# A change to a kernel

A Trainium2 kernel in raw Bass. Each change is traced through the code before it is run; then its result is given, and at the end why.

## The inputs

The reference program's inputs, by name, type and shape:

~~~text
L0_attn_x: float32 [4, 1024, 128]
L0_attn_w_q: float32 [128, 128]
L0_attn_w_k: float32 [128, 128]
L0_attn_w_v: float32 [128, 128]
L0_ffn_wg: float32 [128, 8]
L0_ffn_W: float32 [8, 128, 128]
L0_ffn_b: float32 [8, 128]
L1_attn_Wu: float32 [128, 128]
L1_attn_bu: float32 [128]
L1_attn_Wv: float32 [128, 128]
L1_attn_bv: float32 [128]
L1_attn_W1: float32 [64, 64]
L1_attn_b1: float32 [64]
L1_attn_W2: float32 [64, 64]
L1_attn_b2: float32 [64]
L1_attn_W3: float32 [64, 128]
L1_attn_b3: float32 [128]
L1_attn_Wo: float32 [128, 128]
L1_attn_bo: float32 [128]
L1_ffn_Wg: float32 [128, 8]
L1_ffn_W1: float32 [8, 128, 256]
L1_ffn_b1: float32 [8, 256]
L1_ffn_W2: float32 [8, 256, 128]
L1_ffn_b2: float32 [8, 128]
~~~

## The kernel

This version passes the check below. Parts that the changes do not touch are left out, as marked.

~~~python
from contextlib import ExitStack
import numpy as np
import concourse.bass as bass
from concourse import mybir
F32 = mybir.dt.float32
BF16 = mybir.dt.bfloat16
I32 = mybir.dt.int32
ALU = mybir.AluOpType
ACT = mybir.ActivationFunctionType
X = mybir.AxisListType.X
P = 128
D = 128
B, L = 4, 1024
T = B * L
NT = T // P
# ... lines 16 to 139 left out
PAIRS1 = TILES1 // 2
# ... lines 141 to 172 left out
        vu = [("vu", k) for k in range(len(VU_ORDER))]
        return (vu[:5] + [("t", 2 * B - 2), ("t", 2 * B - 1)] + vu[5:8] + [("g", B - 1)] + vu[8:12] + [("rc", 2)] + vu[12:]
                + [("fw", c) for c in range(NC)])
    if FORWARD_AT[1] <= r < FORWARD_AT[1] + NC // 2:
        return [("fw", NC + 2 * (r - FORWARD_AT[1]) + u) for u in range(2)]
    for h in range(HALF):
        at = INVERSE_AT[h]
        if at <= r < at + NC // 2:
            return [("inv", NC * h + 2 * (r - at) + u) for u in range(2)]
        k = r - BACK_AT[h]
        if 0 <= k <= 4:
            return ([("yt", 4 * h + k)] if k < 4 else []) + ([("wo", 4 * h + k - 1)] if k else [])
    return []
def two_layer_kernel(nc, x_in, cst_in, rope_in, fw_in, iv_in, pe_in, wqk_in, wvg_in, w0_in, b0_in,
                     fsmall_in, wv_in, wu_in, wg1_in, bvuo_in, wo_in,
                      w12_in, out):
    ctx = ExitStack()
    with ctx:
        def sb(name, shape, dt=F32):
            return ctx.enter_context(nc.sbuf_tensor(name, shape, dt))
        def ps(name, shape):
            return ctx.enter_context(nc.psum_tensor(name, shape, F32))
        def sem(name):
            return ctx.enter_context(nc.semaphore(name))
        slots0 = nc.dram_tensor("slots0", (SLOTS0, ROWW), F32, kind="Internal").ap()
        slots1 = nc.dram_tensor("slots1", (SLOTS1, ROWW), F32, kind="Internal").ap()
        moe0 = nc.dram_tensor("moe0", (T, D), F32, kind="Internal").ap()
        moe1 = nc.dram_tensor("moe1", (2 * T, D), F32, kind="Internal").ap()
        xres = sb("xres", [P, NT, D])
        row = sb("row", [P, NT, ROWW])
        xT = sb("xT", [P, T])
        cst = sb("cst", [P, NCONST])
        identb = sb("identb", [P, P], BF16)
        beforeb = sb("beforeb", [P, P], BF16)
        maskb = sb("maskb", [P, P], BF16)
        onesb = sb("onesb", [P, P], BF16)
        w0 = sb("w0", [P, E, D])
        bias = sb("bias", [P, NBIAS])
        biasb = sb("biasb", [P, NBIAS], BF16)
        pickb = sb("pickb", [P, P], BF16)
        w12 = sb("w12", [P, E, W_COLS])
        ring = sb("ring", [P, W_RING * W_COLS])
        wv = sb("wv", [P, D])
        wu = sb("wu", [P, D])
        wg1 = sb("wg1", [P, E])
        wo = sb("wo", [P, D])
        mats = sb("mats", [P, NC, 4, P])
        hspec = sb("hspec", [P, NC, 2, D])
        hspec0 = sb("hspec0", [P, 2, 2, D])
        pair_w = [ring[:, 2 * n * W_COLS:2 * (n + 1) * W_COLS].rearrange("p (n h) -> p n h", h=W_COLS) for n in range(RING_PAIRS)]
        stats = sb("stats", [P, NT, 6])
        mv = sb("mv", [P, NT, 2])
        rstd = sb("rstd", [P, NT])
        veps = sb("veps", [P, NT])
        nbias = veps
        xs = sb("xs", [P, UNROLL, ROWW])
# ... lines 229 to 238 stand in the diff
        m2 = sb("m2", [P, NT])
        best = sb("best", [P, NT])
        gate0 = sb("gate0", [P, NT])
        gate1 = sb("gate1", [P, NT])
        gate2 = sb("gate2", [P, NT])
        em2 = sb("em2", [P, NT])
        slot0 = sb("slot0", [P, NT], I32)
        slot1 = sb("slot1", [P, NT], I32)
        slot2 = sb("slot2", [P, NT], I32)
        cnt_i = sb("cnt_i", [P, E], I32)
        cnt_t = sb("cnt_t", [P, E], I32)
        ntile = sb("ntile", [P, E])
        ctile = sb("ctile", [P, E])
        base = sb("base", [P, E])
        ones8 = sb("ones8", [P, E])
        ecnt = sb("ecnt", [1, TILES1H])
        expert = sb("expert", [1, TILES1], I32)
        WORK = 17408
        work = sb("work", [P, WORK])
        place = [0]
        def part(n, shape=None, **kw):
            a = work[:, place[0]:place[0] + n]
            place[0] += n
            assert place[0] <= WORK
            return a.rearrange(shape, **kw) if shape else a
        rope = part(2 * L, "p (a m) -> p a m", a=2)
        wqk = part(4 * D, "p (a e) -> p a e", a=4)
        wvg = part(VGW)
        vsb = part(NT * D, "p (i d) -> p i d", d=D)
        negmax = part(NT)
        rsum = part(NT)
        rrec = part(NT)
        y0 = part(J * D, "p (j d) -> p j d", d=D)
        qk = [part(2 * L, "p (a m) -> p a m", a=2) for _ in range(2)]
        rtmp = part(2 * 512, "p (a m) -> p a m", a=2)
        prob = [part(L) for _ in range(2)]
        pT = [part(L, "p (j q) -> p j q", q=P) for _ in range(2)]
        hx, ht, hg, pe_sb = (w12[:, :, :].rearrange("p e h -> p (e h)")[:, n * L:(n + 1) * L] for n in range(4))
        y0_groups = [y0, *(ring[:, n * J * D:(n + 1) * J * D].rearrange("p (j d) -> p j d", d=D) for n in range(2)), y0]
        fw_small = ring[:, 0:2 * FO + D + 2]
        filt_v, filt_spec = ys, hspec
        filt_pm = hx.rearrange("p (a j w) -> p a j w", a=2, w=D)
        filt_ej = ht[:, 0:4 * D].rearrange("p (s x w) -> p s x w", s=2, w=D)
        filt_uv = hg[:, 0:4 * D].rearrange("p (s a w) -> p s a w", s=2, w=D)
        f1w, f2w = fw_small[0:FO, 0:FO], fw_small[0:FO, FO:2 * FO]
        f3w = fw_small[0:FO + 1, 2 * FO:2 * FO + D]
        f1b, f2b = fw_small[0:FO, 2 * FO + D:2 * FO + D + 1], fw_small[0:FO, 2 * FO + D + 1:2 * FO + D + 2]
        place[0] = 0
        uu = part(NT * D, "p (i d) -> p i d", d=D)
        vv = [part(J * W, "p (j w) -> p j w", w=W) for _ in range(HALF)]
        spec0 = part(NC * 2 * W)
        spec = [a.rearrange("p (c a w) -> p c a w", a=2, w=W) for a in (spec0, xT[:, :])]
        yT = spec0
        moe_back = [xT[:, n * 1024:(n + 1) * 1024].rearrange("p (i k d) -> p i k d", k=2, d=D) for n in range(NT // 8)]
        moe_back_a = [row[:, HT * b:HT * (b + 1), :].rearrange("p i w -> p (i w)")[:, 0:2 * J * D]
                      .rearrange("p (i k d) -> p i k d", k=2, d=D) for b in range(2)]
# ... lines 295 to 303 left out
        S = [ps(f"psS{n}", [P, 2, 512]) for n in range(2)]
        TP = [ps(f"psT{n}", [P, 512]) for n in range(2)]
        O = [ps(f"psO{n}", [P, 512]) for n in range(2)]
        SB = [S[0][:, 0, :], S[0][:, 1, :], S[1][:, 0, :], S[1][:, 1, :]]
# ... lines 308 to 385 left out
        o_done = sem("o_done")
# ... lines 387 to 390 left out
        e_y = [sem(f"e_y{l}") for l in range(2)]
# ... lines 392 to 394 left out
        e_ha = sem("e_ha")
# ... lines 396 to 410 left out
        b_full = sem("b_full")
        b_free = sem("b_free")
        conv_done = sem("conv_done")
        yt_full = sem("yt_full")
        yt_free = sem("yt_free")
        wo_full = sem("wo_full")
        wo_done = sem("wo_done")
        back_a_loaded = [sem(f"back_a_loaded{b}") for b in range(2)]
        back_loaded = [sem(f"back_loaded{n}") for n in range(NT // 8)]
        gated2 = sem("gated2")
        sums_a = sem("sums_a")
        out_a = sem("out_a")
        out_ready = sem("out_ready")
        stored = sem("stored")
        issued = sem("issued")
        T_USES, O_USES = [], []
        for n in range(NT):
            T_USES += [("p", n, c) for c in range((n % J + 4) // 4)]
            if n == FILT_RADIX_AT - 1:
                T_USES += [("h", 0), ("h", 1)]
            if n in (FILT_DFT_AT, FILT_DFT_AT + 1):
                T_USES += [("f", 2 * (n - FILT_DFT_AT) + u) for u in range(2)]
            if n:
                O_USES.append(("o", n - 1))
            T_USES += [("x", e) for e in expert0_at(n)]
            O_USES += [("y", e) for e in expert0_at(n - 1)]
            if gates_at(n):
                g = GATES_AT.index(n)
                T_USES += [("t", 2 * g), ("t", 2 * g + 1)]
                O_USES.append(("g", g))
            if n == COUNTS_AT:
                O_USES.append(("c", 1))
        O_USES.append(("o", NT - 1))
        T_AT = {use: u for u, use in enumerate(T_USES)}
        O_AT = {use: u for u, use in enumerate(O_USES)}
        SECOND = [n for n in range(NT) if n % J >= 4]
        def t_bank(*use):
            return TP[T_AT[use] % 2]
        def o_bank(*use):
            return O[O_AT[use] % 2]
        def pt_full_at(n, c):
            return sum(use[0] == "p" for use in T_USES[:T_AT[("p", n, c)] + 1])
        def wait_emptied(eng, uses, u):
            if u < 2:
                return
            kind, n, *c = uses[u - 2]
            if kind == "p":
                eng.wait_ge(*((pt_dve, SECOND.index(n) + 1) if c[0] else (pt_act, n + 1)))
            elif kind == "c":
                eng.wait_ge(rt, routing_step(n - 1, R1_CUM))
            else:
                if kind == "t":
                    n += 2 * B
                if kind == "h":
                    n = 4 * n + 3
                eng.wait_ge({"h": filt_v_done, "x": e_xT[0], "f": fs_free, "t": tr_free, "g": lg1_done, "o": o_done, "y": e_ys[0]}[kind], n + 1)
# ... lines 467 to 477 stand in the diff
                done = {"vu": uv_taken, "t": tr_free, "g": lg1_done, "fw": x_free, "inv": b_free, "yt": yt_free, "wo": wo_done}
                eng.wait_ge(done[kind], n + 1 + (2 * B if kind == "t" else 0))
        S_USES = [("pr", 0), ("pr", 1), ("s", 0)]
        for n in range(NT):
            for b, h in projections_at(n):
                S_USES += [("pr", 4 * b + 2 * h + u) for u in range(2)]
            if n + 1 < NT:
                S_USES.append(("s", n + 1))
            if n in FILT_AT:
                S_USES.append(("f", FILT_AT.index(n)))
        LAST_S, seen = {}, {}
        for use in S_USES:
# ... lines 490 to 495 stand in the diff
            tt, stt = eng.tensor_tensor, eng.scalar_tensor_tensor
            def did(ins):
                ins.then_inc(steps, 1)
                count[0] += 1
                return count[0]
            def after(step):
                eng.wait_ge(steps, step)
            p_, m_ = pm_[:, 0], pm_[:, 1]
            if count[0]:
                after(count[0])
            s1 = did(tt(p_, v[:, 0:4], v[:, 4:8], ALU.add))
            yield
            s2 = did(tt(m_, v[:, 0:4], v[:, 4:8], ALU.subtract))
            yield
            after(s1)
            did(tt(a[:, 1], p_[:, 0:2], p_[:, 2:4], ALU.subtract))
            yield
            s4 = did(tt(uv_[:, 0], p_[:, 0:2], p_[:, 2:4], ALU.add))
            yield
            after(s2)
            did(tt(uv_[:, 1, 0], m_[:, 1], m_[:, 3], ALU.subtract))
            yield
            s8 = did(tt(uv_[:, 1, 1], m_[:, 1], m_[:, 3], ALU.add))
            yield
            after(s4)
            did(tt(a[:, 0, 0], uv_[:, 0, 0], uv_[:, 0, 1], ALU.add))
            yield
            did(tt(a[:, 0, 1], uv_[:, 0, 0], uv_[:, 0, 1], ALU.subtract))
            yield
            s11 = did(stt(ej_[:, 0], m_[:, 2:4], RC, v[:, 0:2], ALU.mult, ALU.add))
            yield
            s12 = did(stt(ej_[:, 1], p_[:, 2:4], RC, v[:, 4:6], ALU.mult, ALU.add))
            yield
            after(s8)
            did(stt(a[:, 2], uv_[:, 1], RC, m_[:, 0:3:2], ALU.mult, ALU.add))
            yield
            s10 = did(stt(a[:, 3], uv_[:, 1], -RC, m_[:, 0:3:2], ALU.mult, ALU.add))
            yield
            after(s12)
            did(stt(v[:, 0:2], m_[:, 2:4], -RC, v[:, 0:2], ALU.mult, ALU.add))
            yield
            s14 = did(stt(v[:, 4:6], p_[:, 2:4], -RC, v[:, 4:6], ALU.mult, ALU.add))
            yield
            after(s10)
            did(stt(uv_[:, 0, 0], ej_[:, 1, 1], -TAU, ej_[:, 0, 1], ALU.mult, ALU.add))
            yield
            s16 = did(stt(uv_[:, 0, 1], ej_[:, 0, 1], TAU, ej_[:, 1, 1], ALU.mult, ALU.add))
            yield
            after(s14)
            did(stt(uv_[:, 1, 0], v[:, 1], -TAU, v[:, 5], ALU.mult, ALU.subtract))
            yield
            s18 = did(stt(uv_[:, 1, 1], v[:, 5], -TAU, v[:, 1], ALU.mult, ALU.add))
            yield
            after(s16)
            did(stt(a[:, 4], uv_[:, 0], TC, ej_[:, :, 0], ALU.mult, ALU.add))
# ... lines 551 to 648 left out
        def _(pool):
# ... lines 650 to 683 left out
            def send_back(l, n, dst, bound):
# ... lines 685 to 687 left out
                pool.indirect_dma_start(
                    dst[:, :], bass.IndirectOffsetOnAxis(ap=row_slots[l][m][:, D:ROWW].bitcast(I32), axis=0),
                    ys[:, n % UNROLL, :], None, bounds_check=bound, oob_is_err=False,
# ... lines 691 to 736 left out
            for p in range(PAIRS1):
# ... lines 738 to 744 left out
        def _(act):
# ... lines 746 to 750 left out
            def take_transposes(k0):
                for u in range(2):
                    act.wait_ge(tr_full, k0 + u + 1)
                    act.activation(xT[:, 512 * ((k0 + u) % 8):512 * ((k0 + u) % 8) + 512], TP[u][:, :],
                                   ACT.Copy).then_inc(tr_free, 1)
            def take_values(g):
                take_transposes(2 * g)
                for u in range(4):
# ... lines 759 to 761 left out
                    pv = O[n % 2][:, 0:2 * VGW].rearrange("p (i w) -> p i w", w=VGW)
# ... lines 763 to 842 left out
                                   w12[:, bass.ds(e, 1), :].rearrange("p e h -> p (e h)"), ACT.Copy).then_inc(e_w, 1)
            exp_rows(0)
            for n in range(NT):
                take_pt(n)
                if n + 1 < NT:
                    exp_rows(n + 1)
                if n in FILT_AT:
                    act.wait_ge(filt_loaded, 32)
                    filter_layer(FILT_AT.index(n))
                if n - 1 in FILT_AT:
                    filter_tanh(FILT_AT.index(n - 1))
                if n == FILT_RADIX_AT - 1:
                    filter_values()
                if n in (FILT_DFT_AT, FILT_DFT_AT + 1):
                    for u in range(2):
                        filter_spectrum(2 * (n - FILT_DFT_AT) + u)
                if n == FILT_DFT_AT + 2:
                    filter_class0()
                if 0 <= n - SPLIT_AT < 2 * len(PARTS) and (n - SPLIT_AT) % 2 == 0:
                    split_bias((n - SPLIT_AT) // 2)
                for g, part in NORM_AT.get(n, []):
                    norm_rows(g, part)
                if gates_at(n):
                    g = GATES_AT.index(n)
                    for u in (2 * g, 2 * g + 1):
                        take_transposed(u, t_bank("t", u))
                    take_gates(g, o_bank("g", g))
                if n == COUNTS_AT - 1:
                    routing_exp(0)
                if n == COUNTS_AT:
                    second_exp(0)
                for e in expert0_at(n):
                    act.wait_ge(e_t[0], e + 1)
                    if e >= 2:
                        act.wait_ge(e_y[0], e - 1)
                    act.activation(xsT0[e % 2], t_bank("x", e)[:, :], ACT.Copy).then_inc(e_xT[0], 1)
            def take_projection(u):
                act.wait_ge(uvg_full, u + 1)
                if u == 8:
                    act.wait_ge(y0_used, NT)
                unit = VU_ORDER[u]
                q = unit % 8
                b, j = divmod(4 * q, J)
                o = vv[b // 2][:, j:j + 4, (b % 2) * D:(b % 2 + 1) * D] if unit < 8 else uu[:, 4 * q:4 * q + 4, :]
                act.activation(o, c_bank("vu", u).rearrange("p (t d) -> p t d", d=D), ACT.Copy).then_inc(uv_taken, 1)
            def take_inverse(v):
                act.wait_ge(b_full, v + 1)
                act.activation(spec[v // NC][:, v % NC, :, :].rearrange("p a w -> p (a w)"),
                               c_bank("inv", v), ACT.Copy).then_inc(b_free, 1)
            def take_y(q):
                act.wait_ge(yt_full, q + 1)
                act.activation(yT[:, 512 * q:512 * q + 512], c_bank("yt", q), ACT.Copy).then_inc(yt_free, 1)
            def take_rows(p):
                act.wait_ge(e_t[1], p + 1)
                if p >= 2:
                    act.wait_ge(e_h, p - 1)
# ... lines 899 to 913 stand in the diff
                        take_projection(k)
                    if kind == "t":
                        take_transposed(k, c_bank("t", k))
                    if kind == "g":
                        take_gates(k, c_bank("g", k))
                        routing_exp(1)
                    if kind == "rc":
                        second_exp(1)
                    if kind == "inv":
# ... lines 923 to 932 stand in the diff
                    i = HT + 4 * m + t
                    last = act.activation(moe_back[m][:, t, 1, :], moe_back[m][:, t, 1, :], ACT.Copy,
                                          scale=gate2[:, i:i + 1])
                last.then_inc(gated2, 1)
        @block.tensor
        def _(pe):
            def mm(o, lhsT, rhs, start=True, stop=True):
                return pe.matmul(o, lhsT, rhs, start=start, stop=stop)
            def transpose_tokens(k):
                for u in range(2):
                    n = 2 * k + u
                    if n >= 2:
                        pe.wait_ge(tr_free, n - 1)
                    for q in range(4):
                        i = 4 * (n % 8) + q
                        pe.wait_ge(xn_done, NT * (k // B) + i + 1)
                        last = pe.transpose(TP[u][:, q * P:(q + 1) * P], row[:, i, 0:D], ident)
                    last.then_inc(tr_full, 1)
            def values_and_gates(g):
                for u in range(4):
                    n = 4 * g + u
                    pe.wait_ge(tr_free, 2 * g + u // 2 + 1)
                    if n >= 2:
                        pe.wait_ge(vg_free, n - 1)
                    for q in range(2):
                        i = 2 * n + q
                        last = mm(O[n % 2][:, q * VGW:(q + 1) * VGW], xT[:, i * P:(i + 1) * P], wvg)
                    last.then_inc(vg_full, 1)
            def routing_counts(k, bank):
                half = k - 1 if k else None
                pe.wait_ge(rt, routing_step(half, R1_OH) if k else R0_OH)
                n = E * (HT if k else NT)
                mm(bank[:, 0:n], beforeb[:, :], one_hots(half))
                mm(bank[:, n:2 * n], onesb[:, :], one_hots(half)).then_inc(rt_mm, 1)
            def filter_layer(k):
                if k:
                    pe.wait_ge(f_dve, 2 * k)
                if k < 2:
                    wait_scores_bank(("f", k))
                    for h in range(2):
                        r = (pe_sb[0:FO, :], hg[0:FO, :])[k][:, 512 * h:512 * h + 512]
                        last = mm(S[0][0:FO, h, :], (f1w, f2w)[k], r)
                else:
                    pe.wait_ge(twos_done, 1)
                    for j in range(J):
                        if j % 4 == 0:
                            wait_emptied(pe, T_USES, T_AT[("h", j // 4)])
                        last = mm(t_bank("h", j // 4)[:, (j % 4) * P:(j % 4) * P + P], hg[0:FO + 1, j * P:(j + 1) * P], f3w)
                last.then_inc(f_full, 1)
            def dft(o, a, c, s):
                for n in range(2):
                    mm(o[n], mats[:, c, 2 * n, :], a[:, 0, :], stop=False)
                    last = mm(o[n], mats[:, c, 2 * n + 1, :], a[:, 1, :], start=False)
                last.then_inc(s, 1) if s else None
            def filter_spectrum(u):
                pe.wait_ge(fw_loaded, 16)
# ... lines 989 to 993 left out
            def project(b, h):
                for u in (2 * h, 2 * h + 1):
# ... lines 996 to 998 left out
                    for a in range(2):
                        last = mm(slot[:, a, :], wqk[:, 2 * (u % 2) + a, :],
                                  xT[:, b * L + 512 * (u // 2):b * L + 512 * (u // 2) + 512])
                    last.then_inc(pr_full, 1)
            def scores(n):
# ... lines 1004 to 1007 left out
                for c in range((i + 4) // 4):
                    w = min(512, (i + 1) * P - 512 * c)
                    diagonal = c == i // 4
                    last = mm(S[n % 2][:, c, 0:w], q, qk[b % 2][:, 1, 512 * c:512 * c + w], stop=not diagonal)
                    if diagonal:
                        last = mm(S[n % 2][:, c, w - P:w], identb[:, :], maskb[:, :], start=False)
                last.then_inc(s_full, 1)
            def wait_scores_bank(use):
                before = LAST_S[use]
                if before is not None:
                    kind, n = before
                    pe.wait_ge(*{"pr": (rope_mul, 2 * n + 2), "s": (exp_done, n + 1), "f": (f_act, 3 * n + 1)}[kind])
# ... lines 1020 to 1028 left out
            def weigh_values(n):
# ... lines 1030 to 1032 left out
                for j in range(i + 1):
                    if j == 4:
                        pe.wait_ge(pt_dve, SECOND.index(n) + 1)
                    last = mm(o_bank("o", n)[:, 0:D], pT[n % 2][:, j, :], vsb[:, b * J + j, :], start=j == 0, stop=j == i)
# ... lines 1037 to 1042 left out
            def gates(g, bank):
                pe.wait_ge(l1_w_loaded, 16 * N_L1W)
                for i in range(J * g, J * g + J):
                    pe.wait_ge(tr_free, 2 * B + i // 4 + 1)
                    last = mm(bank[:, (i % J) * E:(i % J) * E + E], xT[:, i * P:(i + 1) * P], wg1[:, :])
# ... lines 1048 to 1055 left out
            def expert0_out(e):
# ... lines 1057 to 1059 left out
                for t in range(GROUP):
                    last = mm(o_bank("y", e)[:, t * D:(t + 1) * D], xsT0[e % 2][:, t * P:(t + 1) * P], w0[:, e, :])
                last.then_inc(e_y[0], 1)
# ... lines 1063 to 1074 left out
            routing_counts(0, O[0])
# ... lines 1076 to 1106 left out
                    routing_counts(1, o_bank("c", 1))
            weigh_values(NT - 1)
            def bias_of_four_tiles(o, at):
                mm(o.rearrange("p (t d) -> p t d", d=D), pickb[0:96, :],
                   biasb[0:96, at:at + D].unsqueeze(1).to_broadcast([96, 4, D]), stop=False)
            def project_vu(u):
                wait_c_emptied(pe, "vu", u)
                unit = VU_ORDER[u]
                o = c_bank("vu", u)
                bias_of_four_tiles(o, (BV_AT, BU_AT)[unit // 8])
                for t in range(4):
                    i = 4 * (unit % 8) + t
                    last = mm(o[:, t * D:(t + 1) * D], xT[:, i * P:(i + 1) * P], (wv, wu)[unit // 8][:, :], start=False, stop=t == 3)
                last.then_inc(uvg_full, 1)
            pe.wait_ge(exp_done, NT)
            pe.wait_ge(split_done, len(PARTS))
            pe.wait_ge(pick_done, 4)
            def forward(u):
                if u % NC == 0:
                    pe.wait_ge(rad, RAD_F * (u // NC + 1))
                pe.wait_ge(*((mats_loaded[u % NC], 32) if u >= NC else (fw_loaded, 16)))
                wait_c_emptied(pe, "fw", u)
                o = c_bank("fw", u)
                dft([o[:, 0:W], o[:, W:2 * W]], spec[u // NC][:, u % NC, :, :], u % NC, x_full)
            def inverse(v):
                hf, c = divmod(v, NC)
                pe.wait_ge(y_ready, v + 1)
                pe.wait_ge(mats_loaded[c], (16, 48)[hf])
                wait_c_emptied(pe, "inv", v)
                o = c_bank("inv", v)
                dft([o[:, 0:W], o[:, W:2 * W]], spec[hf][:, c, :, :], c, b_full)
            def transpose_y(q):
                if q % 4 == 0:
                    pe.wait_ge(conv_done, 2 * (q // 4) + 2)
                wait_c_emptied(pe, "yt", q)
                for t in range(4):
                    b, j = divmod(4 * q + t, J)
                    last = pe.transpose(c_bank("yt", q)[:, t * P:(t + 1) * P],
                                        vv[b // 2][:, j, (b % 2) * D:(b % 2 + 1) * D], ident)
                last.then_inc(yt_full, 1)
            def project_y(q):
                pe.wait_ge(yt_free, q + 1)
                wait_c_emptied(pe, "wo", q)
                bias_of_four_tiles(c_bank("wo", q), BO_AT)
                for t in range(4):
                    i = 4 * q + t
                    o = c_bank("wo", q)[:, t * D:(t + 1) * D]
                    last = mm(o, yT[:, i * P:(i + 1) * P], wo[:, :], start=False, stop=t == 3)
                last.then_inc(wo_full, 1)
            def expert_rows(p):
                if p:
                    pe.wait_ge(e_xT[1], p)
                for t in range(2):
                    n = 2 * p + t
                    pe.wait_ge(xs_loaded[n % RING[1]], turn(1, n))
                    last = pe.transpose(TP[0][:, t * P:(t + 1) * P], row_slots[1][n % RING[1]][:, 0:D], ident)
# ... lines 1163 to 1174 stand in the diff
                if p >= 2:
                    pe.wait_ge(e_ys[1], p - 1)
                else:
                    pe.wait_ge(o_done, NT)
# ... lines 1179 to 1191 stand in the diff
                    if kind == "t":
                        wait_c_emptied(pe, "t", k)
                        transpose_norms(k, c_bank("t", k))
                    if kind == "g":
                        wait_c_emptied(pe, "g", k)
                        gates(k, c_bank("g", k))
                    if kind == "rc":
                        wait_c_emptied(pe, "rc", k)
                        routing_counts(k, c_bank("rc", k))
                    if kind == "fw":
                        forward(k)
                    if kind == "inv":
                        inverse(k)
                    if kind == "yt":
# ... lines 1206 to 1215 stand in the diff
            def norm_stats(k):
                g = k % B
                if k < B:
                    dve.wait_ge(x_loaded[g], 16)
                for i in range(J * g, J * g + J):
                    dve.bn_stats(stats[:, i, :], xres[:, i, :]).then_inc(stats_done, 1)
                dve.wait_ge(stats_done, J * (k + 1))
                for i in range(J * g, J * g + J):
                    dve.bn_aggr(mv[:, i, :], stats[:, i, :]).then_inc(aggr_done, 1)
            def norm_rows(k, a=0, n=J):
                g = k % B
                dve.wait_ge(rstd_done, J * k + a + n)
                for i in range(J * g + a, J * g + a + n):
                    ts(row[:, i, 0:D], xres[:, i, :], mv[:, i, 0:1], rstd[:, i:i + 1], ALU.subtract,
                       ALU.mult).then_inc(xn_done, 1)
            def filter_cubic(k):
                dve.wait_ge(f_act, 3 * k + 2)
                stt(ht[0:FO, :], ht[0:FO, :], 1.0, hx[0:FO, :], ALU.add, ALU.mult).then_inc(f_dve, 1)
            def filter_gelu(k):
                dve.wait_ge(f_act, 3 * k + 3)
                stt(hg[0:FO, :], hg[0:FO, :], 1.0, hx[0:FO, :], ALU.add, ALU.mult).then_inc(f_dve, 1)
            n_rt = [0]
            def rstep(ins):
                ins.then_inc(rt, 1)
                n_rt[0] += 1
                yield
                dve.wait_ge(rt, n_rt[0])
            def best_expert(half, n):
                src, rel, score = logits(half), table(REL, half), table(SCORE, half)
                yield from rstep(dve.tensor_reduce(m1[:, 0:n], ei(src), X, ALU.max))
                yield from rstep(tt(rel[:, :, :], src[:, :, :], over_e(m1, n), ALU.subtract))
                yield from rstep(stt(score[:, :, :], rel[:, :, :], 0.0, over_i("rank", n), ALU.is_ge, ALU.mult))
                yield from rstep(dve.tensor_reduce(best[:, 0:n], ei(score), X, ALU.max))
                yield from rstep(tt(table(OH1, half)[:, :, :], score[:, :, :], over_e(best, n), ALU.is_equal))
            def inverse_sum(half, n, gate):
                yield from rstep(dve.tensor_reduce(best[:, 0:n], ei(table(EXPL, half)), X, ALU.add))
                yield from rstep(dve.reciprocal(gate, best[:, 0:n]))
            def earlier_tokens(k, half, n, bank):
                cum, score = flat(table(CUM, half)), flat(table(SCORE, half))
                dve.wait_ge(rt_mm, k + 1)
                before, total = bank[:, 0:E * n], bank[:, E * n:2 * E * n]
                yield from rstep(dve.tensor_tensor_scan(cum, col("carry_half" if k else "carry"), total, 0.0, ALU.mult, ALU.add))
                yield from rstep(tt(score, cum, total, ALU.subtract))
                yield from rstep(tt(score, score, before, ALU.add))
            def routing0():
                oh1, oh2, score = table(OH1), table(OH2), table(SCORE)
                yield from best_expert(None, NT)
                yield from rstep(dve.tensor_copy(one_hots(), flat(oh1)))
                assert n_rt[0] == R0_OH
                dve.wait_ge(rt_exp, 1)
                yield from inverse_sum(None, NT, gate0[:, :])
                yield from earlier_tokens(0, None, NT, O[0])
                assert n_rt[0] == R0_CUM
                yield from rstep(stt(flat(oh2), flat(score), float(CAP), flat(oh1), ALU.is_lt, ALU.mult))
                yield from rstep(tt(score[:, :, :], score[:, :, :], over_i("e_cap"), ALU.add))
                yield from rstep(stt(flat(score), flat(score), -FAR, flat(oh2), ALU.add, ALU.mult))
# ... lines 1272 to 1438 left out
            def attention_row(n):
                dve.wait_ge(o_full, n + 1)
                dve.wait_ge(rrec_done, n + 1)
                stt(xres[:, n, :], o_bank("o", n)[:, 0:D], rrec[:, n:n + 1], xres[:, n, :], ALU.mult,
                    ALU.add).then_inc(o_done, 1)
            def expert0_bias(e):
# ... lines 1445 to 1447 left out
                dve.wait_ge(e_y[0], e + 1)
                tt(ys[:, GROUP * (e % 2):GROUP * (e % 2 + 1), :], o_bank("y", e)[:, :].rearrange("p (t d) -> p t d", d=D),
                   y0[:, e, :].unsqueeze(1).to_broadcast([P, GROUP, D]), ALU.add).then_inc(e_ys[0], 1)
            def add_experts(i):
                g, j = divmod(i, J)
                dve.wait_ge(y0_loaded[g], 16)
                dve.wait_ge(o_done, i + 1)
# ... lines 1455 to 1508 left out
                    norm_rows(2 * B - 1, 0, J // 2)
                    add_tiles(NT - 2, NT - 1)
            attention_row(NT - 1)
            add_tiles(NT - 1, NT)
            norm_rows(2 * B - 1, J // 2, J // 2)
            def product(u):
                hf, c = divmod(u, NC)
                dve.wait_ge(x_full, u + 1)
                if u:
                    dve.wait_ge(y_ready, u)
                t_ = prod
                for a in range(2):
                    shape, x_ = ([P, 2, 2, D], "p (a b d) -> p a b d") if c == 0 else ([P, 4, D], "p (a d) -> p a d")
                    kw = dict(a=2, d=D) if c == 0 else dict(d=D)
                    h_ = hspec0[:, a, :, :].unsqueeze(2) if c == 0 else hspec[:, c, a, :].unsqueeze(1)
                    o_ = t_[a].rearrange("p a w -> p (a w)").rearrange(x_, **kw)
                    tt(o_, c_bank("fw", u).rearrange(x_, **kw), h_.to_broadcast(shape), ALU.mult).then_inc((pmul, x_free)[a], 1)
                dve.wait_ge(pmul, u + 1)
                dve.wait_ge(x_free, u + 1)
                y = spec[hf][:, c]
                tt(y[:, 0], t_[0][:, 0], t_[1][:, 1], ALU.subtract)
                tt(y[:, 1], t_[0][:, 1], t_[1][:, 0], ALU.add).then_inc(y_ready, 1)
            def radix_back(hf):
                dve.wait_ge(y_ready, NC * (hf + 1))
                dve.wait_ge(b_free, NC * (hf + 1))
                yield from radix_inverse(spec[hf], vv[hf])
                for b in range(2 * hf, 2 * hf + 2):
                    v_ = vv[hf][:, :, (b % 2) * D:(b % 2 + 1) * D]
                    tt(v_, v_, uu[:, J * b:J * b + J, :], ALU.mult).then_inc(conv_done, 1)
                    yield
            def first_sums():
                for b in range(2):
                    dve.wait_ge(back_a_loaded[b], 16)
                    dve.wait_ge(wo_done, 4)
                    for k, gate in enumerate((gate1, gate2)):
                        if k:
                            dve.wait_ge(sums_a, 2 * J * b + J)
                        for j in range(J):
                            i = J * b + j
                            stt(xres[:, i, :], moe_back_a[b][:, j, k, :], gate[:, i:i + 1], xres[:, i, :], ALU.mult,
                                ALU.add).then_inc(sums_a, 1)
                            yield
            def radix_passes():
                dve.wait_ge(uv_taken, 4)
                yield from radix_forward(dve, rad, n_rad, vv[0], spec[0], pm, ej, uv)
                dve.wait_ge(uv_taken, 16)
                yield from radix_forward(dve, rad, n_rad, vv[1], spec[1], pm, ej, uv)
                for hf in range(HALF):
                    yield from radix_back(hf)
            def add_y(q):
                dve.wait_ge(wo_full, q + 1)
                r_ = xres[:, 4 * q:4 * q + 4, :]
                tt(r_, c_bank("wo", q).rearrange("p (t d) -> p t d", d=D), r_, ALU.add).then_inc(wo_done, 1)
            def expert1_out(p):
                m = 2 * p % UNROLL
                for n in (2 * p, 2 * p + 1):
# ... lines 1565 to 1571 stand in the diff
            take(passes, RADIX_FIRST)
            take(second_routing, R1_OH)
            take(passes, RAD_F - RADIX_FIRST)
            finish(second_routing)
            dve.wait_ge(hspec_done, 4)
            for c in range(NC):
                product(c)
# ... lines 1579 to 1590 stand in the diff
            assert next(passes, None) is None
            finish(sums)
            for m in range(NT // 8):
                dve.wait_ge(back_loaded[m], 16)
                q = NT // 8 + m
                r_ = xres[:, 4 * q:4 * q + 4, :]
                for t in range(4):
                    i = 4 * q + t
                    last = stt(xres[:, i, :], moe_back[m][:, t, 0, :], gate1[:, i:i + 1], xres[:, i, :], ALU.mult, ALU.add)
                last.then_inc(out_a, 1)
                dve.wait_ge(out_a, m + 1)
                dve.wait_ge(gated2, m + 1)
                tt(r_, r_, moe_back[m][:, :, 1, :], ALU.add).then_inc(out_ready, 1)
def kernel(**inputs):
    import concourse.bacc as bacc
    from concourse.bass_utils import run_bass_kernel_spmd
    a = {k: np.asarray(v) for k, v in inputs.items()}
    fw, iv = dft_matrices()
    wq, wk = a["L0_attn_w_q"], a["L0_attn_w_k"]
    swap = np.arange(D) ^ 1
    args = {
        "x": a["L0_attn_x"],
        "cst": constants(),
        "rope": rope_tables(),
        "fw": fw,
        "iv": iv,
        "pe": position_table(),
        "wqk": np.concatenate([wq.T, wq[swap].T, wk.T, wk[swap].T], 1),
        "wvg": np.concatenate([a["L0_attn_w_v"].T, a["L0_ffn_wg"]], 1),
        "w0": a["L0_ffn_W"].transpose(2, 0, 1),
        "b0": a["L0_ffn_b"],
        "fsmall": np.concatenate([
            np.pad(np.concatenate([a["L1_attn_W1"], a["L1_attn_W2"]], 1), ((0, 1), (0, 0))),
            np.concatenate([a["L1_attn_W3"], a["L1_attn_b3"][None]], 0),
            np.pad(np.stack([a["L1_attn_b1"], a["L1_attn_b2"]], 1), ((0, 1), (0, 0)))], 1),
        "wv": a["L1_attn_Wv"],
        "wu": a["L1_attn_Wu"],
        "wg1": a["L1_ffn_Wg"],
        "bvuo": np.concatenate([a["L1_attn_bv"], a["L1_attn_bu"], a["L1_attn_bo"]]),
        "wo": a["L1_attn_Wo"],
        "w12": np.concatenate([
            a["L1_ffn_W1"],
            a["L1_ffn_b1"].reshape(E, 2, P).transpose(0, 2, 1),
            a["L1_ffn_W2"].reshape(E, 2, P, D).transpose(0, 2, 1, 3).reshape(E, P, 2 * D),
            np.broadcast_to(a["L1_ffn_b2"][:, None, :], (E, P, D))], 2),
    }
    nc = bacc.Bacc("TRN2", target_bir_lowering=False, num_devices=1, dynamic_dma_scratch_size=4096)
    arrays, aps = {}, []
    for name, v in args.items():
        v = np.ascontiguousarray(v)
        arrays[f"in_{name}"] = v
        aps.append(nc.dram_tensor(f"in_{name}", v.shape, mybir.dt.from_np(v.dtype), kind="ExternalInput").ap())
    aps.append(nc.dram_tensor("out", (B, L, D), F32, kind="ExternalOutput").ap())
    two_layer_kernel(nc, *aps)
    return run_bass_kernel_spmd(nc, [arrays], core_ids=[0]).results[0]["out"]
~~~

## The check

Each version is built for the chip and then run in the instruction-level simulator with its race detector on. The run must end, and the outputs must be finite and agree with the reference within bounds. A version can fail by a data race, a semaphore race, a deadlock, NaN or inf, wrong values, a read of memory that it has not written, or a refusal by the build. The simulator fills memory that was never written with NaN and refuses most reads of bytes that still belong to an earlier tile.

## Change 1, to the kernel above

~~~diff
--- before.py
+++ after.py
@@ -229,10 +229,10 @@
         ys = sb("ys", [P, UNROLL, D])
         xsT = sb("xsT", [P, 2, 2 * P])
         tables = sb("tables", [P, 6, E, NT])
-        hT = sb("hT", [P, 4, P])
+        hT = sb("hT", [P, 2, 4, P])
         late = sb("late", [P, GROUP * P])
         ecmp = late[0:1, 0:TILES1H * E].rearrange("p (n e) -> p n e", e=E)
-        xsT0 = [hT[:, :, :].rearrange("p f q -> p (f q)"), late[:, :]]
+        xsT0 = [hT[:, 0, :, :].rearrange("p f q -> p (f q)"), late[:, :]]
         lg = sb("lg", [P, E, NT])
         ohb = sb("ohb", [P, E, NT], BF16)
         m1 = sb("m1", [P, NT])
@@ -467,11 +467,11 @@
         C_USES = [use for r in range(PRELUDE, PAIRS1) for use in conv_at(r)]
         C_AT = {use: u for u, use in enumerate(C_USES)}
         def c_bank(*use):
-            return SB[C_AT[use] % 4]
+            return SB[C_AT[use] % 3]
         def wait_c_emptied(eng, *use):
-            if C_AT[use] < 4:
+            if C_AT[use] < 3:
                 return
-            kind, n = C_USES[C_AT[use] - 4]
+            kind, n = C_USES[C_AT[use] - 3]
             if kind == "rc":
                 eng.wait_ge(rt, routing_step(n - 1, R1_CUM))
             else:
@@ -490,6 +490,10 @@
             slot = {"s": use[1] % 2, "pr": (use[1] + 1) % 2, "f": 0}[use[0]]
             LAST_S[use] = seen.get(slot)
             seen[slot] = use
+        def hidden_bank(p):
+            return (TP[1], O[1])[p % 2]
+        def out_bank(p):
+            return (O[0][:, :], SB[3])[p % 2][:, 0:2 * D]
         def wait_sent_back(eng, l, n):
             eng.wait_ge(sent_back[n % RING[l]], turn(l, n))
         def radix_forward(eng, steps, count, v, a, pm_, ej_, uv_):
@@ -899,15 +903,18 @@
                 act.activation(xsT[:, p % 2, :], TP[0][:, 0:2 * P], ACT.Copy).then_inc(e_xT[1], 1)
             def hidden(p):
                 act.wait_ge(e_h, p + 1)
-                if p:
-                    act.wait_ge(e_y[1], p)
+                if p >= 2:
+                    act.wait_ge(e_y[1], p - 1)
                 for k in range(4):
-                    last = act.activation(hT[:, k, :], TP[1][:, k * P:(k + 1) * P], ACT.Relu,
+                    last = act.activation(hT[:, p % 2, k, :], hidden_bank(p)[:, k * P:(k + 1) * P], ACT.Relu,
                                           bias=pair_w[p % RING_PAIRS][:, k // 2, B1_AT + k % 2:B1_AT + k % 2 + 1])
                 last.then_inc(e_ha, 1)
             act.wait_ge(y0_used, (B - 1) * J)
             for r in range(PRELUDE, PAIRS1):
+                if 0 <= r + 1 < PAIRS1:
+                    hidden(r + 1)
                 if 0 <= r + 2 < PAIRS1:
+                    take_rows(r + 2)
                     copy_weights(r + 2)
                 for kind, k in conv_at(r):
                     if kind == "vu":
@@ -923,10 +930,6 @@
                         take_inverse(k)
                     if kind == "yt":
                         take_y(k)
-                if 0 <= r + 1 < PAIRS1:
-                    hidden(r + 1)
-                if 0 <= r + 2 < PAIRS1:
-                    take_rows(r + 2)
             for m in range(NT // 8):
                 act.wait_ge(back_loaded[m], 16)
                 for t in range(4):
@@ -1163,12 +1166,14 @@
                 last.then_inc(e_t[1], 1)
             def expert_hidden(p):
                 pe.wait_ge(e_xT[1], p + 1)
-                if p:
-                    pe.wait_ge(e_ha, p)
+                if p >= 2:
+                    pe.wait_ge(e_ha, p - 1)
+                else:
+                    pe.wait_ge(o_done, NT)
                 pe.wait_ge(e_w, 2 * p + 2)
                 for t in range(2):
                     for f in range(2):
-                        last = mm(TP[1][:, (2 * t + f) * P:(2 * t + f + 1) * P],
+                        last = mm(hidden_bank(p)[:, (2 * t + f) * P:(2 * t + f + 1) * P],
                                   pair_w[p % RING_PAIRS][:, t, f * P:(f + 1) * P], xsT[:, p % 2, t * P:(t + 1) * P])
                 last.then_inc(e_h, 1)
             def expert_out(p):
@@ -1179,13 +1184,15 @@
                 pe.wait_ge(e_ha, p + 1)
                 for t in range(2):
                     we = pair_w[p % RING_PAIRS][:, t, W2_AT:B2_AT]
-                    o = O[p % 2][:, t * D:(t + 1) * D]
-                    mm(o, hT[:, 2 * t, :], we[:, 0:D], stop=False)
-                    last = mm(o, hT[:, 2 * t + 1, :], we[:, D:2 * D], start=False)
+                    o = out_bank(p)[:, t * D:(t + 1) * D]
+                    mm(o, hT[:, p % 2, 2 * t, :], we[:, 0:D], stop=False)
+                    last = mm(o, hT[:, p % 2, 2 * t + 1, :], we[:, D:2 * D], start=False)
                 last.then_inc(e_y[1], 1)
             for r in range(PRELUDE, PAIRS1):
-                if 0 <= r:
-                    expert_out(r)
+                if 0 <= r + 1 < PAIRS1:
+                    expert_hidden(r + 1)
+                if 0 <= r + 2 < PAIRS1:
+                    expert_rows(r + 2)
                 for kind, k in conv_at(r):
                     if kind == "vu":
                         project_vu(k)
@@ -1206,10 +1213,8 @@
                         transpose_y(k)
                     if kind == "wo":
                         project_y(k)
-                if 0 <= r + 1 < PAIRS1:
-                    expert_hidden(r + 1)
-                if 0 <= r + 2 < PAIRS1:
-                    expert_rows(r + 2)
+                if 0 <= r:
+                    expert_out(r)
         @block.vector
         def _(dve):
             tt, stt, ts = dve.tensor_tensor, dve.scalar_tensor_tensor, dve.tensor_scalar
@@ -1565,7 +1570,7 @@
                     if n >= UNROLL:
                         wait_sent_back(dve, 1, n - UNROLL)
                 dve.wait_ge(e_y[1], p + 1)
-                tt(ys[:, m:m + 2, :], O[p % 2][:, 0:2 * D].rearrange("p (t d) -> p t d", d=D),
+                tt(ys[:, m:m + 2, :], out_bank(p).rearrange("p (t d) -> p t d", d=D),
                    pair_w[p % RING_PAIRS][:, :, B2_AT:W_COLS], ALU.add).then_inc(e_ys[1], 1)
             passes, sums = radix_passes(), first_sums()
             second_routing = routing1(1, c_bank("rc", 2))
@@ -1579,12 +1584,12 @@
             for r in range(PAIRS1):
                 pieces = RADIX_AT.get(r, 0)
                 take(passes, pieces // 2)
-                expert1_out(r)
                 for kind, k in conv_at(r):
                     if kind == "fw":
                         product(k)
                     if kind == "wo":
                         add_y(k)
+                expert1_out(r)
                 take(passes, pieces - pieces // 2)
                 if r >= SUM_AT:
                     take(sums, SUM_PIECES)
~~~

### Trace

1. Hunks in order.
   - `hT` grows from [P, 4, P] to [P, 2, 4, P], and `xsT0[0]` becomes a view of half 0.
   - `c_bank` and `wait_c_emptied` go from modulo 4 to modulo 3, so the conv banks are SB[0..2].
   - New `hidden_bank(p)` gives TP[1] or O[1]. New `out_bank(p)` gives O[0] or SB[3].
   - ACT `hidden` takes the new bank and `hT` half, and its `e_y[1]` wait becomes p-1.
   - In the ACT loop, `hidden(r+1)` and `take_rows(r+2)` move ahead of the conv work.
   - PE `expert_hidden` waits for `e_ha` p-1, or for `o_done` NT when p < 2. `expert_out` takes the new bank.
   - In the PE loop, hidden and rows come first and `expert_out(r)` last.
   - DVE reads `out_bank(p)`, and `expert1_out(r)` follows the conv work.

2. `hT` growth: 512 more fp32, or 2048 bytes per partition. The constants ROWW, NCONST, W_RING and UNROLL are in left-out lines, so the SBUF total cannot be formed. `xsT0[0]` is `hT[:, 0]`, [P, 4, P] flattened to 512 columns, the width that `t_bank("x", e)[:, :]` fills. Can `hidden(0)` overwrite `xsT0[0]` while an `expert0_out` matmul reads it? `hidden(0)` waits for `e_h` 1, which a later PE matmul posts, and the Trainium skill's TensorE page says matmuls complete in program order. The reads are over. `hT[:, 1]` is written by `hidden(1)` before `e_ha` 2, and `expert_out(1)` waits for that.

3. Reuse of `hT`. `hidden(p)` writes half p%2, last read by `expert_out(p-2)`, whose `e_y[1]` increment is number p-1. The wait is `e_y[1] >= p-1`. For p = 2 that is 1, posted by `expert_out(0)`. For p = 0 and 1 no earlier expert pair used the half. Closed by that wait.

4. Hidden banks. `expert_hidden(p)` overwrites the bank that `hidden(p-2)` read, and `e_ha >= p-1` counts exactly that. First use of O[1] is at p = 1: the attention readers of the O banks are DVE `attention_row`, DVE `expert0_bias`, DVE's routing (`earlier_tokens`) and ACT `take_gates`. `o_done >= NT` comes after every earlier DVE read in a strict FIFO. For ACT, `e_xT[1] >= 2` comes from `take_rows(1)`, after `take_gates` of the attention loop. TP[1] at p = 0: the final probability transposes were emptied before `weigh_values(NT-1)` (its `pt_dve` wait is printed), and ACT's copy precedes `take_rows(0)`. Both banks are free.

5. Out banks. Even p uses O[0], odd p uses SB[3], i.e. `S[1][:, 1, :]`. Does a conv use still land on SB[3]? `C_AT[use] % 3` gives only 0, 1, 2. Each SB entry is 512 fp32, one whole PSUM bank, so neighbours do not collide. The last score tile n = 31 is in S[1], and `pe.wait_ge(exp_done, NT)` stands before the loop. For p = 3 the wait `e_ys[1] >= 2` means DVE has finished `expert1_out(1)`, the previous reader of SB[3]. DVE reads 2*D columns, and PE writes t = 0 and 1, both halves. The two accumulation groups per bank run one after the other, so the second start hurts no open group.

6. Three conv banks, run by hand. The long round has uses vu0..4 at 0..4, t at 5 and 6, vu5..7 at 7..9, g at 10, vu8..11 at 11..14, rc at 15, vu12..15 at 16..19, fw from 20.
   - Use 3 (vu3) waits for `uv_taken` 1.
   - Use 8 (vu6) waits for t at 5: its k is 2B-2, so tr_free 4B-1, which is n+1+2B.
   - Use 13 waits for g: `lg1_done` B.
   - Use 18 (vu14) waits for rc, the R1_CUM step.

   Does DVE reach R1_CUM without vu14? The printed prelude takes RAD_F radix pieces, which wait only for `uv_taken` 4, then `finish(second_routing)`. It precedes the wait for `uv_taken` 16. ACT's `second_exp(1)` stands before vu12, and no line shows it needing vu14.
   - Use 23 (fw3) waits for `x_free` 1 from `product(0)`, whose input is fw0. No cycle.

7. Late banks: yt0, yt1, wo0, yt2, wo1, yt3, wo2, wo3. wo1 waits on yt1 two places of work earlier; yt3 waits on wo0, added by DVE two rounds earlier. The names in `done` all count kinds in increasing n, so n+1 still identifies the right use at distance 3.

8. Expert chain through the loops, taking r = -2, -1, 0 since `expert_rows(0)` belongs to r = -2.
   - r = -2: PE rows(0); ACT take_rows(0), copy_weights(0).
   - r = -1: PE `expert_hidden(0)` needs `e_xT[1]` 1 and `e_w` 2, both already posted. ACT `hidden(0)` follows, then take_rows(1), copy_weights(1).
   - r = 0: PE hidden(1) needs `e_w` 4, from ACT at r = -1; rows(2) needs `e_xT[1]` 2, same origin; then conv and `expert_out(0)` with `e_ha` 1.
   - Middle r: ACT `hidden(r+1)` needs `e_h` r+2, from the head of the PE round, and `e_y[1]` r, from the tail of PE round r-1.
   - Last: r = PAIRS1-1 skips both heads, and `expert_out` closes it.

   `take_rows(r+2)` overwrites `xsT` half r%2 after `e_h >= r+1`, so hidden(r) is finished.

9. Can `expert_rows(0)`, which now stands at the head of its PE round, hang? It needs `xs_loaded`. If those rows needed the second routing, whose counts are in conv, PE would have to issue those counts first. The tables are split: `routing_counts(1, o_bank("c", 1))` serves the first half during attention, and TILES1H is a half count. The first rows therefore appear to need only the first half. The loader's own waits are left out.

10. Does `copy_weights(r+2)` or a row load depend on pair r, which now finishes after conv? RING_PAIRS and RING[1] are left out. The late PE conv uses wait on ACT copies or DVE adds of earlier rounds: with two uses a round, distance 3 reaches back; `project_y` needs `yt_free` from the round before. So a weight wait on pair r would still be met. For rows, `ys` is indexed with GROUP*(e%2) and UNROLL, which is two groups deep, so a reused row slot plausibly belongs to a pair already sent.

11. DVE order. Its tail pieces of round r follow `expert1_out(r)`, which now needs PE conv(r) finished. Would PE conv(r) need those tail pieces? `transpose_y` waits for `conv_done` and `forward(NC)` for `rad`. RADIX_AT, BACK_AT and FORWARD_AT are left out. A hang arises only if the producing pieces share the round's tail; nothing printed shows that. `product` and `add_y` before `expert1_out` need only PE conv, which is now also earlier, so both engines were reordered alike.

12. Operands: ACT and DVE read PSUM in fp32, each DVE add has one PSUM input (the weights are in SBUF), and PE writes PSUM only. All legal.

13. Weighing: bank ownership and every changed count agree. What remains is a possible hang in steps 9 to 11, in lines not printed. The riskiest new access is `expert_out(1)` writing SB[3] beside the conv banks; `pe.wait_ge(exp_done, NT)` and `C_AT[use] % 3` close it. The forecast is a pass.

Verdict before the run: it passes the check (chance of passing: 77 in 100).

### Result

The version passed the check. It also gave the right result on a Trainium2 chip.

## Why change 1 passed

A near version failed with a data race:

~~~text
PsumBankConflict: PSUM bank conflict (core 0): PE WRITE(psO0) and the earlier DVE READ(psO0) both use PSUM bank 6, partitions 0-31, and nothing orders them: the earlier instruction is DVE instruction #574 and engine PE is only synchronized with DVE instructions through #568.
Prior Instruction I-7034 : DVE TensorTensor wait:S[e_y1]>=1 out=[dt.float32@ys_set:[[1024, 128], [1, 256]]] in=[dt.float32@psO0_set:[[512, 128], [1, 256]], dt.float32@ring_set+514:[[3852, 128], [642, 2], [1, 128]]] op=AluOpType.add  update:S[e_ys1]++1
[cut]
~~~

From that version to this one:

~~~diff
--- before.py
+++ after.py
@@ -468,9 +468,9 @@
         C_AT = {use: u for u, use in enumerate(C_USES)}
         def c_bank(*use):
-            return SB[C_AT[use] % 4]
+            return SB[C_AT[use] % 3]
         def wait_c_emptied(eng, *use):
-            if C_AT[use] < 4:
+            if C_AT[use] < 3:
                 return
-            kind, n = C_USES[C_AT[use] - 4]
+            kind, n = C_USES[C_AT[use] - 3]
             if kind == "rc":
                 eng.wait_ge(rt, routing_step(n - 1, R1_CUM))
@@ -494,5 +494,5 @@
             return (TP[1], O[1])[p % 2]
         def out_bank(p):
-            return O[0][:, 2 * D * (p % 2):2 * D * (p % 2 + 1)]
+            return (O[0][:, :], SB[3])[p % 2][:, 0:2 * D]
         def wait_sent_back(eng, l, n):
             eng.wait_ge(sent_back[n % RING[l]], turn(l, n))
~~~

`expert_out(p)` waits, from p = 2 on, for `e_ys[1]` at p-1. So when PE starts pair p, DVE is known to have read only pairs up to p-2, and neighbouring pairs must write different PSUM banks. `return (O[0][:, :], SB[3])[p % 2][:, 0:2 * D]` does that: even pairs use O[0], odd pairs SB[3]. SB[3] is free because `return SB[C_AT[use] % 3]` keeps the convolution on SB[0..2], with the emptied wait also at distance 3, and `pe.wait_ge(exp_done, NT)` ends the score reads first.

The near version had `O[0][:, 2 * D * (p % 2):2 * D * (p % 2 + 1)]`: disjoint columns but one bank. Its message names a DVE read of `psO0`, 256 columns, that waits for `e_y1` >= 1, hence pair 0. The conflicting PE write to `psO0` is likely pair 1's: besides `e_ha`, which ACT posts, `expert_out(1)` waits only for `o_done` NT, and the message has PE synchronized through DVE #568 while the read is #574.

The deciding rule comes from the message and the Trainium skill's PSUM page: accesses by two engines to one bank and quadrant must be ordered, even at disjoint columns. The run on the chip gave the right result.

The trace in hindsight. The forecast was right. Step 5 decided it: alternating banks, the `e_ys[1]` wait, and the modulo that frees SB[3]. Step 3 closes the matching `hT` risk.

Step 7 is false in "wo1 waits on yt1 two places of work earlier": wo1 is fifth in its own list and yt1 second, so the distance is three uses, one round back. Its conclusion stands.

Steps 9, 10 and 11 rested on left-out lines (the loader's waits, RING_PAIRS, RADIX_AT) and on guesses such as "plausibly belongs to a pair already sent". The pass settles that the build finds room for the SBUF growth of step 2 and that no hang arises from the reordering in steps 9 to 11.

To carry over. When a change moves double-buffered PSUM outputs whose writer waits only for the reader of two turns ago, check that neighbouring turns use different banks rather than different columns of one bank, and that the other users of a borrowed bank have given it up.
